# A change to a kernel

A Trainium2 kernel in raw Bass for eight cores. Each change is traced through the code before it is run; then its result is given, and at the end why.

## The inputs

From the reference program:

~~~python
kernel_name = 'mk_prb_d1_jaxref_4096_f13b20'
def setup_inputs(seed: int = 0):
    np.random.seed(seed)
    _w = jnp.asarray
    def _L0_attn_setup():
        import jax, jax.numpy as jnp
        import numpy as np
        B, S, D = (1, 2048, 4096)
        H = 32
        QL = 1536
        KVL = 512
        DN = 128
        DR = 64
        DV = 128
        BASE = 10000.0
        FACTOR = 40.0
        BFAST, BSLOW = (32.0, 1.0)
        OLD_CTX = 4096.0
        MSCALE = 1.0
        def _yarn_inv_freq():
            freqs = 1.0 / BASE ** (jnp.arange(0, DR, 2, dtype=jnp.float32) / DR)
            wavelengths = 2.0 * jnp.pi / freqs
            ramp = jnp.clip((wavelengths / OLD_CTX - BSLOW) / (BFAST - BSLOW), 0.0, 1.0)
            scale = 1.0 - ramp + ramp * FACTOR
            return (freqs / scale, MSCALE)
        def _apply_rope(x, inv_freq, mscale):
            seq = x.shape[-2]
            pos = jnp.arange(seq, dtype=jnp.float32)
            f = jnp.concatenate([pos[:, None] * inv_freq[None, :]] * 2, axis=-1)
            cos = jnp.cos(f) * mscale
            sin = jnp.sin(f) * mscale
            half = DR // 2
            x1, x2 = (x[..., :half], x[..., half:])
            c1, c2 = (cos[:, :half], cos[:, half:])
            s2 = sin[:, half:]
            return jnp.concatenate([x1 * c1 - x2 * s2, x1 * s2 + x2 * c2], axis=-1)
        key = jax.random.key(seed)
        ks = jax.random.split(key, 10)
        def glorot(k, shape):
            lim = np.sqrt(6.0 / (shape[0] + shape[1])).astype(np.float32)
            return jax.random.uniform(k, shape, jnp.float32, -lim, lim)
        return {'hidden_states': jax.random.normal(ks[0], (B, S, D), jnp.float32), 'w_q_down': glorot(ks[1], (D, QL)), 'w_q_up_nope': glorot(ks[2], (QL, H * DN)), 'w_q_up_rope': glorot(ks[3], (QL, H * DR)), 'w_kv_down': glorot(ks[4], (D, KVL)), 'w_k_rope': glorot(ks[5], (D, DR)), 'w_uk': glorot(ks[6], (H * DN, KVL)), 'w_uv': glorot(ks[7], (H * DV, KVL)), 'w_out': glorot(ks[8], (H * DV, D))}
    _L0_attn_in = _L0_attn_setup()
    def _L0_ffn_setup():
        import jax, jax.numpy as jnp
        import numpy as np
        BATCH, SEQ, D = (2, 2048, 4096)
        K, TOPK, RANK = (64, 16, 16)
        ALPHA = 32.0
        SCALING = ALPHA / RANK
        key = jax.random.key(seed)
        k1, k2, k3, k4 = jax.random.split(key, 4)
        x = jax.random.normal(k1, (BATCH, SEQ, D), dtype=jnp.float32)
        A = jax.random.normal(k2, (K, RANK, D), dtype=jnp.float32) * 0.02
        B = jax.random.normal(k3, (K, D, RANK), dtype=jnp.float32) * 0.02
        Wr = jax.random.normal(k4, (K, D), dtype=jnp.float32) * 0.02
        return {'x': x, 'A': A, 'B': B, 'Wr': Wr}
    _L0_ffn_in = _L0_ffn_setup()
    _d = {
        "L0_attn_hidden_states": _L0_attn_in["hidden_states"],
        "L0_attn_w_q_down": _L0_attn_in["w_q_down"],
        "L0_attn_w_q_up_nope": _L0_attn_in["w_q_up_nope"],
        "L0_attn_w_q_up_rope": _L0_attn_in["w_q_up_rope"],
        "L0_attn_w_kv_down": _L0_attn_in["w_kv_down"],
        "L0_attn_w_k_rope": _L0_attn_in["w_k_rope"],
        "L0_attn_w_uk": _L0_attn_in["w_uk"],
        "L0_attn_w_uv": _L0_attn_in["w_uv"],
        "L0_attn_w_out": _L0_attn_in["w_out"],
        "L0_ffn_A": _L0_ffn_in["A"],
        "L0_ffn_B": _L0_ffn_in["B"],
        "L0_ffn_Wr": _L0_ffn_in["Wr"],
    }
    _x0 = _d["L0_attn_hidden_states"]
    _d["L0_attn_hidden_states"] = jax.random.normal(jax.random.fold_in(jax.random.key(seed), 1), (2, 4096, 4096), dtype=_x0.dtype)
    del _x0
    return _d
~~~

## The kernel

This version passes the check below. Parts that the changes do not touch are left out, as marked.

~~~python
import math
from contextlib import ExitStack
import numpy as np
import ml_dtypes
import concourse.bass as bass
import concourse.mybir as mybir
from concourse.bass_utils import run_bass_kernel_spmd
BF16 = mybir.dt.bfloat16
F32 = mybir.dt.float32
ALU = mybir.AluOpType
ACT = mybir.ActivationFunctionType
AX = mybir.AxisListType.X
B_, S_, D_ = 2, 4096, 4096
H_, QL_, KVL_, DN_, DR_, DV_ = 32, 1536, 512, 128, 64, 128
NE_, RK_ = 64, 16
NTOK = 1024
SCALE = 1.0 / math.sqrt(float(DN_ + DR_))
NEG_BIG = -1.0e9
EPS = 1e-5
bf16 = ml_dtypes.bfloat16
def view3(t_ap, inner):
    n = t_ap.shape[1] // inner
    return t_ap.rearrange("p (c j) -> p c j", c=n)
def build_nc():
    nc = bass.Bass("TRN2", target_bir_lowering=False)
    def din(name, shape, dtype=F32):
        return nc.dram_tensor(name, list(shape), dtype, kind="ExternalInput").ap()
    XKV = din("xkv", (S_, D_))
    XOWN = din("xown", (NTOK, D_))
    WQD = din("wqd", (12, 128, 4096))
    WQN = din("wqn", (32, 128, 1536))
    WQR = din("wqr", (2, 128, 12288))
    WKVC = din("wkvc", (128, 32, 576))
    WUKT = din("wukT", (H_, 128, 512))
    WUVP = din("wuvP", (H_ // 2, 128, 1024))
    WOUT = din("wout", (32, 128, 4096))
    A2 = din("a2", (8, 128, 4096))
    B2 = din("b2", (8, 128, 4096))
    WRT = din("wrt", (128, 2048))
    C_IDB = din("c_idb", (128, 128), BF16)
    C_IDF = din("c_idf", (128, 128), F32)
    C_MASK = din("c_mask", (128, 512), BF16)
    COSQ = din("cosq", (NTOK, DR_))
    SINQ = din("sinq", (NTOK, DR_))
    COSK = din("cosk", (S_, DR_))
    SINK = din("sink", (S_, DR_))
    QNS = nc.dram_tensor("qnope_scr", [128, H_, NTOK], BF16, kind="Internal").ap()
    QRS = nc.dram_tensor("qrope_scr", [128, 16, NTOK], BF16, kind="Internal").ap()
    HGS = nc.dram_tensor("hg_scr", [128, 8, NTOK], BF16, kind="Internal").ap()
    ATS = nc.dram_tensor("attn_scr", [128, H_, NTOK], BF16, kind="Internal").ap()
    WKVCC = nc.dram_tensor("wkvc_c", [128, 18432], BF16, kind="Internal").ap()
    OUT = nc.dram_tensor("out_own", [NTOK, D_], F32, kind="ExternalOutput").ap()
    es = ExitStack()
    with es:
        def sem(name):
            return es.enter_context(nc.semaphore(name))
        def sbuf(name, shape, dtype):
            return es.enter_context(nc.sbuf_tensor(name, list(shape), dtype))
        idb = sbuf("idb", (128, 128), BF16)
        idf = sbuf("idf", (128, 128), F32)
        mask2 = sbuf("mask2", (128, 512), BF16)
        stats = sbuf("stats", (128, 48), F32)
        top16 = sbuf("top16", (128, 16), F32)
# ... lines 64 to 73 left out
        ST = {}
# ... lines 75 to 80 left out
        SB_BYTES = 204800
        big = sbuf("big", (128, SB_BYTES), mybir.dt.uint8)
        def at(name, shape, dtype, off):
            nbytes = int(np.prod(shape[1:])) * mybir.dt.size(dtype)
            assert off % 32 == 0 and off + nbytes <= SB_BYTES, (name, off, nbytes)
            return nc.alloc_sbuf_tensor_at(name, list(shape), dtype,
                                           offset=nc.lookup_mloc(big).addr + off)
        xnfmB = at("xnfmB", (128, 32768), BF16, 0)
# ... lines 89 to 116 left out
        ckvfm = at("ckvfm", (128, 16384), BF16, 96256)
        krp = at("krp", (128, 2048), BF16, 129024)
        kh = [at(f"kh{i}", (128, 4096), BF16, 8192 * i) for i in range(2)]
        vv = [at(f"vv{i}", (128, 8192), BF16, 16384 + 16384 * i) for i in range(2)]
        probs = [at(f"probs{i}", (128, 1024), BF16, 49152 + 2048 * i) for i in range(20)]
        qn = [at(f"qn{i}", (128, 1024), BF16, 90112 + 2048 * i) for i in range(2)]
        wukb = [at(f"wukb{i}", (128, 512), BF16, 94208 + 1024 * i) for i in range(2)]
        probsT = [at(f"probsT{i}", (128, 8192), BF16, 133120 + 16384 * i) for i in range(2)]
        qr = [at(f"qr{i}", (128, 1024), BF16, 165888 + 2048 * i) for i in range(2)]
        wuvb = [at(f"wuvb{i}", (128, 1024), BF16, 169984 + 2048 * i) for i in range(2)]
        attnstg = [at(f"attnstg{i}", (128, 1024), BF16, 174080 + 2048 * i) for i in range(2)]
# ... lines 128 to 132 left out
        ps = [es.enter_context(nc.psum_tensor(f"ps{i}", [128, 1024], F32))
              for i in range(4)]
        def bank(i):
            return ps[i // 2][:, (i % 2) * 512:(i % 2) * 512 + 512]
        def bankb(i):
            return ps[i // 2][:].bitcast(BF16)[:, (i % 2) * 1024:(i % 2) * 1024 + 1024]
        def pair(i):
            return ps[i][:]
        c_in = sem("c_in")
        stage = sem("stage")
# ... lines 143 to 176 left out
        def R(nm, slot):
            return ST[nm + ("Z" if slot else "")]
        def stage_end(e, k):
            e.drain().then_inc(stage, 1)
            e.wait_ge(stage, 5 * k)
# ... lines 182 to 187 left out
        groups = ([("cq", i) for i in range(12)] + [("rt", 0)]
                  + [("h", i) for i in range(8)] + [("qn", i) for i in range(32)])
        NG = len(groups)
        ev_v, ev_s, stg_n = [], [], []
        nv = ns = nst = 0
        for kind, i in groups:
            by_v = kind in ("rt", "h") or i % 2 == 0
            nv += by_v
            ns += not by_v
            ev_v.append(nv if by_v else None)
            ev_s.append(None if by_v else ns)
            stg_n.append(nst if kind in ("h", "qn") else None)
            nst += kind in ("h", "qn")
        head_units = []
        for p in (3, 2, 1, 0):
            for u in range(p + 1):
                for qt in (2 * p + 1, 2 * p):
                    head_units.append((p, qt, u, 2 * u, min(2, qt + 1 - 2 * u)))
        NU = len(head_units)
        NT = H_ * NU
# ... lines 208 to 210 left out
        n_first = len(jobs)
        job_at = {}
        K_AT = (0, 1, 2, 3, 5, 6, 7, 9)
        V_AT = (11, 12, 13, 14, 15, 16, 17, 18)
        for tick in range(NT + 11):
            h, j = divmod(tick, NU)
            job = None
            if j in (4, 8, 10) and h:
# ... lines 219 to 225 left out
            if job:
                job_at[tick] = len(jobs)
                jobs.append(job)
        BY_DVE = (4, 8, 10, 13, 19)
        job_tick = {n: t for t, n in job_at.items()}
        jv, js, ready = {}, {}, {}
        nv = ns = 0
        for n, job in enumerate(jobs):
            by_v = n % 2 == 0 if n < n_first else job_tick[n] % NU in BY_DVE
            if by_v:
                nv += 1
                jv[n] = nv
            else:
                ns += 1
                js[n] = ns
# ... lines 241 to 253 left out
        def sp_ln_load(e, st, ch, src):
            s = lnsem[st]
            sl = ch % 2
            if ch >= 2:
                e.wait_ge(s["xn"], ch - 1)
                e.wait_ge(s["sq"], ch - 1)
            e.dma_start(out=xbuf[sl][:, 0:2048], in_=src[:, 0:2048]).then_inc(s[f"x{sl}"], 16)
            e.dma_start(out=xbuf[sl][:, 2048:4096], in_=src[:, 2048:4096]).then_inc(s[f"x{sl}"], 16)
        def dve_ln_sum(e, st, ch):
            s = lnsem[st]
            sl = ch % 2
            e.wait_ge(s[f"x{sl}"], 32 * (ch // 2 + 1))
            e.drain()
            e.reduce_sum(R("xsum", sl), xbuf[sl][:, 0:2048], AX)
# ... lines 268 to 306 left out
        def act_ln_rstd(e, st, ch):
            s = lnsem[st]
            sl = ch % 2
            e.wait_ge(s["var"], ch + 1)
            if ch >= 2:
                e.wait_ge(s["xn"], ch - 1)
            e.drain()
            e.activation(R("lnv", sl), R("varv", sl), ACT.Ln)
            e.drain()
            e.activation(R("rstd", sl), R("lnv", sl), ACT.Exp,
                         scale=-0.5).then_inc(s["rstd"], 1)
        def pe_ln_trans(e, st, ch, banks):
            s = lnsem[st]
            nb = len(banks)
            e.wait_ge(s["xn"], ch + 1)
            for gi in range(4):
                bk = banks[gi % nb]
                done = ch * 2 + gi // 2 + 1 - nb // 2
                if done > 0:
                    e.wait_ge(s["tcv"] if gi % 2 == 0 else s["tcs"], done)
                for k in range(8):
                    dc = gi * 8 + k
                    t = e.transpose(bankb(bk)[:, k * 128:(k + 1) * 128],
                                    xn_tm[ch % 2][:, dc * 128:(dc + 1) * 128], idb[:])
                t.then_inc(s["tr"], 1)
        def dve_ln_copy(e, st, ch, banks, slab3, col):
            s = lnsem[st]
            for gi in (0, 2):
                e.wait_ge(s["tr"], 4 * ch + gi + 1)
                e.tensor_copy(slab3[:, gi * 8:(gi + 1) * 8, col:col + 128],
                              view3(bankb(banks[gi % len(banks)]), 128)).then_inc(s["tcv"], 1)
        def act_ln_copy(e, st, ch, banks, slab3, col):
            s = lnsem[st]
            for gi in (1, 3):
                e.wait_ge(s["tr"], 4 * ch + gi + 1)
                e.copy(slab3[:, gi * 8:(gi + 1) * 8, col:col + 128],
                       view3(bankb(banks[gi % len(banks)]), 128)).then_inc(s["tcs"], 1)
        OB = (4, 5, 6, 7)
        KBK = (6, 7)
        def pe_group(e, n):
# ... lines 347 to 349 left out
            if n >= 2:
                if ev_v[n - 2] is not None:
                    e.wait_ge(g_ev_v, ev_v[n - 2])
                else:
                    e.wait_ge(g_ev_s, ev_s[n - 2])
            nk = 12 if kind == "qn" else 32
            src = cq3 if kind == "qn" else xnfmB3
            wid = 64 if kind == "rt" else 128
            if (kind, i) == ("qn", 0):
                e.wait_ge(g_ev_s, 6)
            for dc in range(nk):
# ... lines 361 to 366 left out
        def pool_group_load(e, n):
# ... lines 368 to 375 left out
            elif kind == "h":
                e.dma_start(out=wbuf[sl][:], in_=A2[i]).then_inc(w_in[sl], 16)
            else:
                e.dma_start(out=wbuf[sl][:, 0:1536], in_=WQN[i]).then_inc(w_in[sl], 16)
        def dve_group_copy(e, n):
# ... lines 381 to 385 left out
            elif kind == "rt":
                e.tensor_copy(routf[:], pair(sl)[0:64, :]).then_inc(g_ev_v, 1)
            else:
                ss = stg_n[n] % 2
                if stg_n[n] >= 2:
                    e.wait_ge(stg_out[ss], 16 * (stg_n[n] // 2))
                if kind == "h":
                    e.wait_ge(gd_in, 16)
                    e.tensor_tensor(qn_stg[ss][:], pair(sl), gdup[:], ALU.mult).then_inc(g_ev_v, 1)
                else:
                    e.tensor_scalar(qn_stg[ss][:], pair(sl), SCALE, None, ALU.mult).then_inc(g_ev_v, 1)
        def act_group_copy(e, n):
            kind, i = groups[n]
            sl = n % 2
            e.wait_ge(g_mm, n + 1)
            if kind == "cq":
                e.copy(cq3[:, i, :], pair(sl)).then_inc(g_ev_s, 1)
            else:
                ss = stg_n[n] % 2
                if stg_n[n] >= 2:
                    e.wait_ge(stg_out[ss], 16 * (stg_n[n] // 2))
                e.mul(qn_stg[ss][:], pair(sl), SCALE).then_inc(g_ev_s, 1)
        def sp_group_store(e, n):
            kind, i = groups[n]
            ss = stg_n[n] % 2
            if ev_v[n] is not None:
                e.wait_ge(g_ev_v, ev_v[n])
            else:
                e.wait_ge(g_ev_s, ev_s[n])
            e.dma_start(out=(HGS if kind == "h" else QNS)[:, i, :],
                        in_=qn_stg[ss][:]).then_inc(stg_out[ss], 16)
        def pe_gate(e):
            e.wait_ge(g_ev_v, ev_v[12])
            for tc in range(8):
                if tc:
                    e.wait_ge(rt_v, 2 * tc)
                e.transpose(bank(4)[:, 0:64], routf[0:64, tc * 128:(tc + 1) * 128],
                            idf[0:64, 0:64]).then_inc(rt_tr, 1)
                e.wait_ge(rt_g, tc + 1)
                e.transpose(bank(5)[0:64, 0:128], rtm[:], idf[:]).then_inc(rt_tr, 1)
# ... lines 426 to 428 left out
                e.tensor_copy(rtm[:], bank(4)[:, 0:64])
                e.drain()
                e.max(top16[:, 0:8], rtm[:])
                e.drain()
                e.match_replace(gtmp[:], top16[:, 0:8], rtm[:], -3e38)
                e.drain()
                e.max(top16[:, 8:16], gtmp[:])
                e.drain()
                e.tensor_scalar(ST["negm16"], top16[:, 0:1], -1.0, None,
                                ALU.mult).then_inc(rt_v, 1)
                e.wait_ge(rt_s, tc + 1)
                e.reciprocal(ST["linv16"], ST["l16"])
                e.tensor_scalar(gtmp[:], rtm[:], top16[:, 15:16], None, ALU.is_ge)
                e.drain()
                e.tensor_scalar(ST["scl2"], ST["linv16"], 2.0, None, ALU.mult)
                e.tensor_mul(rtm[:], efb[:], gtmp[:])
                e.drain()
                e.tensor_scalar(rtm[:], rtm[:], ST["scl2"], None, ALU.mult).then_inc(rt_g, 1)
                e.wait_ge(rt_tr, 2 * tc + 2)
                e.tensor_copy(gdup[0:64, tc * 128:(tc + 1) * 128],
                              bank(5)[0:64, 0:128]).then_inc(rt_v, 1)
        def act_gate(e):
            for tc in range(8):
                e.wait_ge(rt_v, 2 * tc + 1)
                e.activation(top16e[:], top16[:], ACT.Exp, bias=ST["negm16"],
                             accum_out=ST["l16"])
                e.drain()
                e.activation(efb[:], rtm[:], ACT.Exp, bias=ST["negm16"]).then_inc(rt_s, 1)
        def pe_rope(e):
            e.wait_ge(wqr_in, 128)
            for tc in range(8):
                tsl = tc % 2
                for drt in range(4):
                    if tc:
                        e.wait_ge(rq_v, 4 * (tc - 1) + drt + 1)
                    for qc in range(12):
                        m = e.matmul(bank(drt), cq3[:, qc, tc * 128:(tc + 1) * 128],
                                     view3(wqrb[:], 2048)[:, qc, drt * 512:(drt + 1) * 512],
                                     start=(qc == 0), stop=(qc == 11))
                    m.then_inc(rq_mm, 1)
                for gi in range(4):
                    bk = 4 + gi % 2
                    e.wait_ge(rq_v, 4 * tc + gi + 1)
                    done = 2 * tc + gi // 2
                    if done:
                        e.wait_ge(rq_cv if gi % 2 == 0 else rq_cs, done)
                    for k in range(4):
                        fc = gi * 4 + k
                        t = e.transpose(bankb(bk)[:, k * 128:(k + 1) * 128],
                                        qro_tm[tsl][:, fc * 128:(fc + 1) * 128], idb[:])
                    t.then_inc(rq_tr, 1)
        def dve_rope(e):
            for tc in range(8):
                tsl = tc % 2
                e.wait_ge(rq_tab[tsl], 32 * (tc // 2 + 1))
                for drt in range(4):
                    e.wait_ge(rq_mm, 4 * tc + drt + 1)
                    if tc >= 2:
                        e.wait_ge(rq_tr, 4 * (tc - 1))
                    pb3 = view3(bank(drt), 64)
                    ct = ctab[tsl][:].unsqueeze(1).broadcast_to([128, 8, 64])
                    slo = stab[tsl][:, 0:32].unsqueeze(1).broadcast_to([128, 8, 32])
                    shi = stab[tsl][:, 32:64].unsqueeze(1).broadcast_to([128, 8, 32])
                    e.drain()
                    e.tensor_tensor(view3(tba[:], 64), pb3, ct, ALU.mult)
                    e.tensor_tensor(view3(tbb[:], 64)[:, :, 0:32], pb3[:, :, 32:64], slo, ALU.mult)
                    e.tensor_tensor(view3(tbb[:], 64)[:, :, 32:64], pb3[:, :, 0:32], shi, ALU.mult)
                    e.drain()
                    e.tensor_add(qro_tm[tsl][:, drt * 512:(drt + 1) * 512],
                                 tba[:], tbb[:]).then_inc(rq_v, 1)
                for gi in (0, 2):
                    k = 4 * tc + gi
                    e.wait_ge(rq_tr, k + 1)
                    if k >= 2:
                        e.wait_ge(rq_out[0], 16 * (k // 2))
                    e.tensor_copy(tr_stg[0][:], bankb(4)[:, 0:512]).then_inc(rq_cv, 1)
        def act_rope(e):
            for tc in range(8):
                for gi in (1, 3):
                    k = 4 * tc + gi
                    e.wait_ge(rq_tr, k + 1)
                    if k >= 2:
                        e.wait_ge(rq_out[1], 16 * (k // 2))
                    e.copy(tr_stg[1][:], bankb(5)[:, 0:512]).then_inc(rq_cs, 1)
        def sp_rope_tab(e, tc):
            tsl = tc % 2
            if tc >= 2:
                e.wait_ge(rq_v, 4 * (tc - 1))
            e.dma_start(out=ctab[tsl][:], in_=COSQ[tc * 128:(tc + 1) * 128, :]).then_inc(rq_tab[tsl], 16)
            e.dma_start(out=stab[tsl][:], in_=SINQ[tc * 128:(tc + 1) * 128, :]).then_inc(rq_tab[tsl], 16)
        def sp_rope(e):
            sp_rope_tab(e, 0)
            for tc in range(8):
                if tc < 7:
                    sp_rope_tab(e, tc + 1)
                for gi in range(4):
                    e.wait_ge(rq_cv if gi % 2 == 0 else rq_cs, 2 * tc + gi // 2 + 1)
                    e.dma_start(out=QRS[:, gi * 4:(gi + 1) * 4, tc * 128:(tc + 1) * 128],
                                in_=view3(tr_stg[gi % 2][:], 128)).then_inc(rq_out[gi % 2], 16)
        def pe_kv(e, t):
            if t == 0:
                e.wait_ge(wkv_in, 32)
            e.wait_ge(lnsem["k"]["tcv"], 4 * (t + 1))
            e.wait_ge(lnsem["k"]["tcs"], 4 * (t + 1))
            if t:
                e.wait_ge(kv_e0, t)
                e.wait_ge(kv_e1, t)
                e.wait_ge(kv_kr, t)
            for dc in range(32):
                for rc in range(4):
                    e.matmul(bank(rc)[:, 0:256],
                             view3(wkvcb[:], 576)[:, dc, rc * 128:(rc + 1) * 128],
                             slab3P[t % 2][:, dc, :], start=(dc == 0), stop=(dc == 31))
                m = e.matmul(bank(4)[0:64, 0:256], view3(wkvcb[:], 576)[:, dc, 512:576],
                             slab3P[t % 2][:, dc, :], start=(dc == 0), stop=(dc == 31))
            m.then_inc(kv_mm, 1)
        def pe_kv_kt(e, t):
            e.wait_ge(kv_kr, t + 1)
            if t:
                e.wait_ge(kv_krd, t)
            for i4 in range(2):
                m = e.transpose(bank(5)[:, i4 * 64:(i4 + 1) * 64],
                                krraw[0:64, i4 * 128:(i4 + 1) * 128], idf[0:64, 0:64])
            m.then_inc(kv_kt, 1)
        def pe_kv_back(e, t):
            e.wait_ge(kv_rope, t + 1)
            for i4 in range(2):
                m = e.transpose(bankb(5)[0:64, i4 * 128:(i4 + 1) * 128],
                                krtm2[t % 2][:, i4 * 64:(i4 + 1) * 64], idb[:])
            m.then_inc(kv_kb, 1)
        def dve_kv_post(e, t):
            tsl = t % 2
            e.wait_ge(kv_mm, t + 1)
            e.tensor_copy(ckvfm3[:, 0:2, t * 256:(t + 1) * 256],
                          view3(pair(0), 512)[:, :, 0:256]).then_inc(kv_e0, 1)
            e.wait_ge(kv_kt, t + 1)
            e.tensor_copy(krf32[:], bank(5)[:, 0:128]).then_inc(kv_krf, 1)
            e.wait_ge(kv_tab[tsl], 32 * (t // 2 + 1))
            if t >= 2:
                e.wait_ge(kv_kb, t - 1)
            for i4 in range(2):
                pbk = krf32[:, i4 * 64:(i4 + 1) * 64]
                ct = view3(ktabc[tsl][:, 0:128], 64)[:, i4, :]
                slo = view3(ktabs[tsl][:, 0:128], 64)[:, i4, 0:32]
                shi = view3(ktabs[tsl][:, 0:128], 64)[:, i4, 32:64]
                e.drain()
                e.tensor_tensor(krtA[:], pbk, ct, ALU.mult)
                e.tensor_tensor(krtB[:, 0:32], pbk[:, 32:64], slo, ALU.mult)
                e.tensor_tensor(krtB[:, 32:64], pbk[:, 0:32], shi, ALU.mult)
                e.drain()
                m = e.tensor_add(krtm2[tsl][:, i4 * 64:(i4 + 1) * 64], krtA[:], krtB[:])
            m.then_inc(kv_rope, 1)
        def act_kv_post(e, t):
            e.wait_ge(kv_mm, t + 1)
            e.copy(ckvfm3[:, 2:4, t * 256:(t + 1) * 256],
                   view3(pair(1), 512)[:, :, 0:256]).then_inc(kv_e1, 1)
            if t:
                e.wait_ge(kv_kt, t)
            e.copy(krraw[0:64, 0:256], bank(4)[0:64, 0:256]).then_inc(kv_kr, 1)
        def act_kv_back(e, t):
            e.wait_ge(kv_kb, t + 1)
            blk = t // 2
            dst = (krp if blk % 2 == 0 else krodd)[0:64, (blk // 2) * 512 + (t % 2) * 256:]
            e.copy(dst[:, 0:256], bankb(5)[0:64, 0:256]).then_inc(kv_krd, 1)
        def sp_kv_tab(e, t):
            tsl = t % 2
            if t >= 2:
                e.wait_ge(kv_rope, t - 1)
            e.dma_start(out=view3(ktabc[tsl][:, 0:128], 64),
                        in_=COSK[t * 256:(t + 1) * 256, :].rearrange("(i p) j -> p i j", p=128)
                        ).then_inc(kv_tab[tsl], 16)
            e.dma_start(out=view3(ktabs[tsl][:, 0:128], 64),
                        in_=SINK[t * 256:(t + 1) * 256, :].rearrange("(i p) j -> p i j", p=128)
                        ).then_inc(kv_tab[tsl], 16)
        def cols(t, K, n):
            s4 = K % 4
            return t[:, s4 * 8:(s4 + 1) * 8].rearrange("p (t u) -> p t u", t=2)[:, :, 0:n]
        def col(t, K, qt, u):
            c0 = (K % 4) * 8 + (qt % 2) * 4 + u
            return t[:, c0:c0 + 1]
        def two(t, K):
            return t[:, (K % 4) * 2:(K % 4) * 2 + 2]
        def spair(k):
            return ps[k % 3][:]
        def wait_copied(e, job):
            nv, ns = ready[job]
            if nv:
                e.wait_ge(a_evv, nv)
            if ns:
                e.wait_ge(a_evs, ns)
        def pe_unit(e, k):
            h, j = divmod(k, NU)
            p, qt, u, b0, nb = head_units[j]
            if j == 0:
                e.wait_ge(qn_in[h % 2], 48 * (h // 2 + 1))
            if qt == 7:
                wait_copied(e, ("K", h, b0 + nb - 1))
            if k >= 3:
                e.wait_ge(a_ex, k - 2)
            pp = spair(k)
            for b in range(nb):
                e.matmul(pp[:, b * 512:(b + 1) * 512], qn[h % 2][:, qt * 128:(qt + 1) * 128],
                         kh[h % 2][:, (b0 + b) * 512:(b0 + b + 1) * 512], start=True, stop=False)
            if b0 + nb == qt + 1:
                e.matmul(pp[:, (nb - 1) * 512:nb * 512], idb[:], mask2[:], start=False, stop=False)
            for b in range(nb):
                hb = 64 * b
                m = e.matmul(pp[:, b * 512:(b + 1) * 512],
                             qr[h % 2][hb:hb + 64, qt * 128:(qt + 1) * 128],
                             krp[hb:hb + 64, (b0 // 2) * 512:(b0 // 2 + 1) * 512],
                             start=False, stop=True)
            m.then_inc(a_sc, 1)
        def pe_job(e, n):
            kind, h, i = jobs[n]
            bk = bank(6 + n % 2)
            if n >= 2:
                if n - 2 in jv:
                    e.wait_ge(a_evv, jv[n - 2])
                else:
                    e.wait_ge(a_evs, js[n - 2])
            if kind == "K":
                if i == 0:
                    e.wait_ge(wuk_in[h % 2], 16 * (h // 2 + 1))
                for rc in range(4):
                    m = e.matmul(bk, wukb[h % 2][:, rc * 128:(rc + 1) * 128],
                                 ckvfm3[:, rc, i * 512:(i + 1) * 512],
                                 start=(rc == 0), stop=(rc == 3))
            elif kind == "V":
                if i == 0:
                    e.wait_ge(wuv_in[h % 2], 16 * (h // 2 + 1))
                for x in range(2):
                    t = 2 * i + x
                    for rc in range(4):
                        m = e.matmul(bk[:, x * 256:(x + 1) * 256],
                                     ckvfm3[:, rc, t * 128:(t + 1) * 128],
                                     wuvb[h % 2][:, rc * 256:(rc + 1) * 256],
                                     start=(rc == 0), stop=(rc == 3))
            else:
                K = 4 * h + pair_of[i]
                if i == 3:
                    wait_copied(e, ("V", h // 2, 15))
                e.wait_ge(pt_in[K % 2], 16 * pt_n[(h, i)])
                v3 = view3(vv[(h // 2) % 2][:], 256)
                p3 = view3(probsT[K % 2][:], 256)
                nt = 8 * i + 8
                for t in range(nt):
                    c0 = 0 if t < nt - 4 else 128
                    m = e.matmul(bk[:, c0:256], v3[:, t, (h % 2) * 128:(h % 2) * 128 + 128],
                                 p3[:, t, c0:256], start=(t == 0), stop=(t == nt - 1))
            m.then_inc(a_job, 1)
        def job_copy(e, n, by_v):
            kind, h, i = jobs[n]
            bk = bank(6 + n % 2)
            if kind == "K":
                dst = kh[h % 2][:, i * 512:(i + 1) * 512]
            elif kind == "V":
                dst = vv[h % 2][:, i * 512:(i + 1) * 512]
            else:
                dst = attnstg[h % 2][:, i * 256:(i + 1) * 256]
                bk = bk[:, 0:256]
                if i == 3 and h >= 2:
                    e.wait_ge(at_out[h % 2], 16 * (h // 2))
            e.wait_ge(a_job, n + 1)
            if by_v:
                e.tensor_copy(dst, bk).then_inc(a_evv, 1)
            else:
                e.copy(dst, bk).then_inc(a_evs, 1)
        def pe_attention(e):
            for n in range(n_first):
                pe_job(e, n)
            for tick in range(NT + 11):
                if tick < NT:
                    pe_unit(e, tick)
                if tick in job_at:
                    pe_job(e, job_at[tick])
        def dve_unit(e, k):
            h, j = divmod(k, NU)
            p, qt, u, b0, nb = head_units[j]
            K = 4 * h + pair_of[p]
            pp = spair(k)[:, 0:512 * nb]
            e.wait_ge(a_sc, k + 1)
            e.reduce_max(col(nm, K, qt, u), pp, AX, negate=True).then_inc(a_mx, 1)
        def dve_pair_min(e, K, p):
            n = p + 1
            e.drain()
            e.tensor_reduce(two(nmin, K), cols(nm, K, n), AX, ALU.min)
            e.drain()
            e.tensor_tensor(cols(dfm, K, n), cols(nm, K, n),
                            two(nmin, K).unsqueeze(2).broadcast_to([128, 2, n]),
                            ALU.subtract).then_inc(a_st, 1)
        def dve_pair_scale(e, K, p):
            n = p + 1
            h = K // 4
            if p == 0:
                e.wait_ge(a_ex, (h + 1) * NU)
                e.reciprocal(cols(gsc, K, 1), cols(lg, K, 1))
            else:
                e.wait_ge(a_fx, 3 * h + pair_of[p] + 1)
                e.tensor_tensor(cols(flg, K, n), cols(fac, K, n), cols(lg, K, n), ALU.mult)
                e.drain()
                e.tensor_reduce(two(lsum, K), cols(flg, K, n), AX, ALU.add)
                e.drain()
                e.reciprocal(two(linv, K), two(lsum, K))
                e.drain()
                e.tensor_tensor(cols(gsc, K, n), cols(fac, K, n),
                                two(linv, K).unsqueeze(2).broadcast_to([128, 2, n]),
                                ALU.mult)
        def dve_probs_scale(e, k):
            h, j = divmod(k, NU)
            p, qt, u, b0, nb = head_units[j]
            K = 4 * h + pair_of[p]
            if u == 0 and qt % 2 == 1:
                e.drain()
            e.tensor_scalar(probs[j][:, 0:512 * nb], probs[j][:, 0:512 * nb],
                            col(gsc, K, qt, u), None, ALU.mult).then_inc(a_ps, 1)
        def dve_attention(e):
            for n in range(n_first):
                if n in jv:
                    job_copy(e, n, True)
            for tick in range(NT + 12):
                h, j = divmod(tick, NU)
                if tick < NT:
                    dve_unit(e, tick)
                    if j in pair_end and pair_end[j]:
                        dve_pair_min(e, 4 * h + pair_of[pair_end[j]], pair_end[j])
                hb, jb = divmod(tick - 1, NU)
                if 0 <= tick - 1 < NT and jb in pair_end:
                    dve_pair_scale(e, 4 * hb + pair_of[pair_end[jb]], pair_end[jb])
                if tick >= 9 and tick - 9 < NT:
                    dve_probs_scale(e, tick - 9)
                if tick - 1 in job_at and job_at[tick - 1] in jv:
                    job_copy(e, job_at[tick - 1], True)
        def act_attention(e):
            for n in range(n_first):
                if n in js:
                    job_copy(e, n, False)
            for tick in range(NT + 12):
                if tick - 1 in job_at and job_at[tick - 1] in js:
                    job_copy(e, job_at[tick - 1], False)
                if tick >= NT:
                    continue
                h, j = divmod(tick, NU)
                p, qt, u, b0, nb = head_units[j]
                K = 4 * h + pair_of[p]
                if u == 0 and qt % 2 == 1 and h:
                    e.wait_ge(pt_in[K % 2], 16 * pt_n[(h - 1, p)])
                e.wait_ge(a_mx, tick + 1)
                e.activation(probs[j][:, 0:512 * nb], spair(tick)[:, 0:512 * nb], ACT.Exp,
                             bias=col(nm, K, qt, u),
                             accum_out=col(lg, K, qt, u)).then_inc(a_ex, 1)
                if j in pair_end and pair_end[j]:
                    e.wait_ge(a_st, 3 * h + pair_of[p] + 1)
                    e.activation(cols(fac, K, p + 1), cols(dfm, K, p + 1), ACT.Exp,
                                 scale=-1.0).then_inc(a_fx, 1)
        def pool_attention(e):
            for i in range(2):
                e.dma_start(out=wukb[i][:], in_=WUKT[i]).then_inc(wuk_in[i], 16)
                e.dma_start(out=wuvb[i][:], in_=WUVP[i]).then_inc(wuv_in[i], 16)
            for h in range(H_):
                if h + 2 < H_:
                    e.wait_ge(a_job, job_no[("K", h, 7)] + 1)
                    e.dma_start(out=wukb[h % 2][:], in_=WUKT[h + 2]).then_inc(wuk_in[h % 2], 16)
                    if h % 2 == 0 and h // 2 + 2 < H_ // 2:
                        hp = h // 2
                        e.wait_ge(a_job, job_no[("V", hp, 15)] + 1)
                        e.dma_start(out=wuvb[hp % 2][:], in_=WUVP[hp + 2]).then_inc(wuv_in[hp % 2], 16)
        def sp_head_load(e, h):
            s = h % 2
            if h >= 2:
                e.wait_ge(a_sc, (h - 1) * NU)
            r0 = 64 * (h % 2)
            e.dma_start(out=qn[s][:], in_=QNS[:, h, :]).then_inc(qn_in[s], 16)
            for hb in (0, 64):
                e.dma_start(out=qr[s][hb:hb + 64, :],
                            in_=QRS[r0:r0 + 64, h // 2, :]).then_inc(qn_in[s], 16)
        def sp_head_out(e, h):
            wait_copied(e, ("P", h, 0))
            e.dma_start(out=ATS[:, h, :], in_=attnstg[h % 2][:]).then_inc(at_out[h % 2], 16)
        def sp_attention(e):
            sp_head_load(e, 0)
            for k in range(NT):
                h, j = divmod(k, NU)
                p, qt, u, b0, nb = head_units[j]
                K = 4 * h + pair_of[p]
                if j == 0 and h + 1 < H_:
                    sp_head_load(e, h + 1)
                if u == 0 and qt % 2 == 1 and K >= 2:
                    h2, p2 = divmod(K - 2, 4)
                    e.wait_ge(a_job, job_no[("P", h2, 3 - p2)] + 1)
                e.wait_ge(a_ps, k + 1)
                e.dma_start_transpose(
                    out=view3(probsT[K % 2][:], 256)[:, 8 * u:8 * u + 4 * nb,
                                                     (qt % 2) * 128:(qt % 2) * 128 + 128],
                    in_=probs[j][:, 0:512 * nb]).then_inc(pt_in[K % 2], 16)
                if j == 7 and h:
                    sp_head_out(e, h - 1)
            sp_head_out(e, H_ - 1)
            e.wait_ge(at_out[0], 256)
            e.wait_ge(at_out[1], 256)
        def pool_out(e):
            for s in range(8):
                for c in range(5):
                    q = 5 * s + c
                    if q >= 8:
                        sd, cd = divmod(q - 8, 5)
                        if cd == 4:
                            e.wait_ge(u_mm, 8 * (sd + 1))
                        else:
                            e.wait_ge(u_ch, 4 * sd + cd + 1)
                    e.dma_start(out=wob[q % 8][:],
                                in_=WOUT[4 * s + c] if c < 4 else B2[s]).then_inc(wo_in[q % 8], 16)
        def pe_out(e):
            for s in range(8):
                for c in range(5):
                    q = 5 * s + c
                    if s == 0:
                        if c < 4:
                            e.wait_ge(cat_in[c], 16)
                        else:
                            e.wait_ge(hg_in, 16)
                    e.wait_ge(wo_in[q % 8], 16 * (q // 8 + 1))
                    for t in range(8):
                        if c == 0 and s:
                            e.wait_ge(u_add, 8 * (s - 1) + t + 1)
                        for i in range(8):
                            src = attn3[:, 8 * c + i, :] if c < 4 else hg3[:, i, :]
                            m = e.matmul(bank(t), src[:, t * 128:(t + 1) * 128],
                                         wob[q % 8][:, i * 512:(i + 1) * 512],
                                         start=(c == 0 and i == 0), stop=(c == 4 and i == 7))
                        if c == 4:
                            m.then_inc(u_mm, 1)
                    if c < 4:
                        m.then_inc(u_ch, 1)
        def dve_out(e):
            for n in range(64):
                s, t = divmod(n, 8)
                e.wait_ge(xd_in[n % 4], 16 * (n // 4 + 1))
                if n >= 4:
                    e.wait_ge(u_out[n % 4], 16 * (n // 4))
                e.wait_ge(u_mm, n + 1)
                e.tensor_tensor(outbf[n % 4][:], bank(t), xdb[n % 4][:], ALU.add).then_inc(u_add, 1)
        def sp_out_load(e, n):
            s, t = divmod(n, 8)
            if n >= 4:
                e.wait_ge(u_add, n - 3)
            e.dma_start(out=xdb[n % 4][:], in_=XOWN[t * 128:(t + 1) * 128,
                                                    s * 512:(s + 1) * 512]).then_inc(xd_in[n % 4], 16)
        def sp_out(e):
            for c in range(4):
                e.dma_start(out=attn3[:, 8 * c:8 * c + 8, :],
                            in_=ATS[:, 8 * c:8 * c + 8, :]).then_inc(cat_in[c], 16)
            e.dma_start(out=hg3, in_=HGS[:, :, :]).then_inc(hg_in, 16)
            for n in range(4):
                sp_out_load(e, n)
            for n in range(64):
                s, t = divmod(n, 8)
                e.wait_ge(u_add, n + 1)
                e.dma_start(out=OUT[t * 128:(t + 1) * 128, s * 512:(s + 1) * 512],
                            in_=outbf[n % 4][:]).then_inc(u_out[n % 4], 16)
                if n + 4 < 64:
                    sp_out_load(e, n + 4)
            for i in range(4):
                e.wait_ge(u_out[i], 256)
        with nc.Block() as blk:
            @blk.tensor
            def _(e):
                e.wait_ge(c_in, 48)
                for ch in range(8):
                    pe_ln_trans(e, "o", ch, OB)
                e.wait_ge(lnsem["o"]["tcv"], 16)
                e.wait_ge(lnsem["o"]["tcs"], 16)
                for n in range(NG):
                    pe_group(e, n)
                    if groups[n][0] == "rt":
                        pe_gate(e)
# ... lines 904 to 989 left out
            def _(e):
                for n in range(NG):
                    pool_group_load(e, n)
                    kind, i = groups[n]
                    if kind == "qn" and i % 4 == 3:
                        j = i // 4
                        if j == 0:
# ... lines 997 to 1008 left out
            def _(e):
                e.dma_start(out=idb[:], in_=C_IDB[:]).then_inc(c_in, 16)
                e.dma_start(out=idf[:], in_=C_IDF[:]).then_inc(c_in, 16)
                e.dma_start(out=mask2[:], in_=C_MASK[:]).then_inc(c_in, 16)
                for ch in range(8):
                    sp_ln_load(e, "o", ch, XOWN[ch * 128:(ch + 1) * 128, :])
                e.wait_ge(rt_v, 16)
                e.dma_start(out=gdup[64:128, :], in_=gdup[0:64, :]).then_inc(gd_in, 16)
                for n in range(NG):
                    if groups[n][0] in ("h", "qn"):
                        sp_group_store(e, n)
                sp_rope(e)
# ... lines 1021 to 1033 left out
                e.wait_ge(kv_krd, 16)
                e.dma_start(out=krp[64:128, :], in_=krodd[:]).then_inc(kd_in, 16)
                e.wait_ge(kd_in, 16)
                stage_end(e, 2)
                sp_attention(e)
                stage_end(e, 3)
                sp_out(e)
    return nc
def _host_tables():
    DRh = DR_ // 2
# ... lines 1044 to 1054 left out
    sin_signed[:, :DRh] = -sin[:, :DRh]
    return cos, sin_signed
def _core_rows(c):
    g = c % 4
    return np.concatenate([np.arange((4 * d + g) * 128, (4 * d + g) * 128 + 128)
                           for d in range(8)])
def kernel(L0_attn_hidden_states, L0_attn_w_q_down, L0_attn_w_q_up_nope,
# ... lines 1062 to 1096 left out
    cos, sin_s = _host_tables()
    idb = np.eye(128, dtype=bf16)
    idf = np.eye(128, dtype=np.float32)
    nc = build_nc()
    in_maps = []
    for c in range(8):
# ... lines 1103 to 1107 left out
        in_maps.append({
# ... lines 1109 to 1112 left out
            "a2": A2, "b2": B2, "wrt": wrt,
            "c_idb": idb, "c_idf": idf, "c_mask": np.ascontiguousarray(mask.astype(bf16)),
            "cosq": np.ascontiguousarray((cos[rows] * SCALE).astype(np.float32)),
            "sinq": np.ascontiguousarray((sin_s[rows] * SCALE).astype(np.float32)),
# ... lines 1117 to 1121 left out
    for c in range(8):
        out[c // 4, _core_rows(c), :] = res.results[c]["out_own"]
    return out
~~~

## The check

Each version is built for the chip and then run in the instruction-level simulator with its race detector on. The run must end, and the outputs must be finite and agree with the reference within bounds. A version can fail by a data race, a semaphore race, a deadlock, NaN or inf, wrong values, a read of memory that it has not written, or a refusal by the build. The simulator fills memory that was never written with NaN and refuses most reads of bytes that still belong to an earlier tile.

## Change 1, to the kernel above

~~~diff
--- before.py
+++ after.py
@@ -626,17 +626,31 @@
             if k >= 3:
                 e.wait_ge(a_ex, k - 2)
             pp = spair(k)
-            for b in range(nb):
-                e.matmul(pp[:, b * 512:(b + 1) * 512], qn[h % 2][:, qt * 128:(qt + 1) * 128],
-                         kh[h % 2][:, (b0 + b) * 512:(b0 + b + 1) * 512], start=True, stop=False)
-            if b0 + nb == qt + 1:
-                e.matmul(pp[:, (nb - 1) * 512:nb * 512], idb[:], mask2[:], start=False, stop=False)
-            for b in range(nb):
-                hb = 64 * b
-                m = e.matmul(pp[:, b * 512:(b + 1) * 512],
-                             qr[h % 2][hb:hb + 64, qt * 128:(qt + 1) * 128],
-                             krp[hb:hb + 64, (b0 // 2) * 512:(b0 // 2 + 1) * 512],
-                             start=False, stop=True)
+            def nope():
+                for b in range(nb):
+                    m = e.matmul(pp[:, b * 512:(b + 1) * 512], qn[h % 2][:, qt * 128:(qt + 1) * 128],
+                                 kh[h % 2][:, (b0 + b) * 512:(b0 + b + 1) * 512],
+                                 start=(k % 2 == 0), stop=(k % 2 == 1))
+                return m
+            def masked():
+                if b0 + nb == qt + 1:
+                    e.matmul(pp[:, (nb - 1) * 512:nb * 512], idb[:], mask2[:], start=False, stop=False)
+            def rope():
+                for b in range(nb):
+                    hb = 64 * b
+                    m = e.matmul(pp[:, b * 512:(b + 1) * 512],
+                                 qr[h % 2][hb:hb + 64, qt * 128:(qt + 1) * 128],
+                                 krp[hb:hb + 64, (b0 // 2) * 512:(b0 // 2 + 1) * 512],
+                                 start=(k % 2 == 1), stop=(k % 2 == 0))
+                return m
+            if k % 2 == 0:
+                nope()
+                masked()
+                m = rope()
+            else:
+                rope()
+                masked()
+                m = nope()
             m.then_inc(a_sc, 1)
         def pe_job(e, n):
             kind, h, i = jobs[n]
@@ -699,8 +713,10 @@
             for tick in range(NT + 11):
                 if tick < NT:
                     pe_unit(e, tick)
-                if tick in job_at:
-                    pe_job(e, job_at[tick])
+                if tick % 2:
+                    for tj in (tick - 1, tick):
+                        if tj in job_at:
+                            pe_job(e, job_at[tj])
         def dve_unit(e, k):
             h, j = divmod(k, NU)
             p, qt, u, b0, nb = head_units[j]
~~~

### Trace

1. The diff has two hunks.
 - `pe_unit`: the three matmul groups become `nope()`, `masked()` and `rope()`. Even `k` keeps the old order. Odd `k` runs rope, mask, nope, and `start`/`stop` follow `k % 2`. It touches `spair(k)` (ps0 to ps2), `qn`, `kh`, `qr`, `krp`, `idb`, `mask2` and the increment of `a_sc`.
 - `pe_attention`: `pe_job` is no longer issued on every tick in `job_at`. It is issued only when `tick % 2` is true, for `tick - 1` and `tick`. It touches banks 6 and 7 and `a_job`.

2. Flags in `pe_unit`, even k. For k=0 (p=3, qt=7, u=0, nb=2), nope has `start=(k % 2 == 0)` True and stop False. The mask runs only if `b0 + nb == qt + 1`; here 2 is not 8, so it is skipped. Rope has start False and stop True. This is the old code exactly.

3. Flags for odd k. Take k=1 (p=3, qt=6, u=0, nb=2): rope b=0 writes the first bank of ps1 with start True, and rope b=1 the second. Nope then adds with start False and stop True. Does rope set the bits over everything that nope later touches? Rope's output is 128 partitions by 512 columns, because lhsT has 128 columns; only the contraction is 64. The PSUM page of the Trainium skill says that a first matmul clears the bits of its whole bank on the quadrants it touches and then sets them over its output, and later ones without the flag add where the bit is set. Each bank gets exactly one start, so the sum is the same three terms. For k=7 (qt=6, u=3, b0=6, nb=min(2,1)=1), the order is rope on bank 0, mask on `pp[:, 0:512]`, nope on the same columns. The mask lands on set bits. This closes.

4. Row tiles in the odd order. Rope b=0 uses rows 0-63 and b=1 uses rows 64-127, so could two row tiles hit one bank together? `pp[:, b * 512:(b + 1) * 512]` sends them to different banks. A mask or nope on all 128 rows follows in the same bank, but its rows overlap those of the earlier rope, so the two are not disjoint row tiles. The even unit's rope b=1 next to the odd unit's rope b=0 goes to a different `spair`. Nothing found here.

5. Names and the increment. `m` in the outer scope is assigned from `rope()` or `nope()`; both return their last matmul, with nb at least 1. The Trainium skill's TensorE page says that matmuls complete in program order, so `m.then_inc(a_sc, 1)` on the last one still covers the unit. The waits on `qn_in` (48 per head covers qn and both qr halves), the K copies and `a_ex` all stand before the first matmul, so rope going first reads nothing early.

6. Second hunk, job order. At odd tick t the loop issues `job_at[t-1]` and then `job_at[t]`, so job numbers keep ascending order and `a_job` counts mean the same jobs. Tick 0's job now follows unit 1.

7. Can the delay deadlock mid-run? DVE copies `job_at[tick - 1]` at its tick t, after `dve_unit(t)`, which needs `a_sc >= t+1`; PE issues that job just after unit t. ACT copies it before exp(t). PE's unit t+1 needs `a_ex >= t-1`, that is exps 0 to t-2, which ACT reaches without the late job. `pe_job` n waits for the copy of n-2, whose tick is at most t-2 when n sits at t; that copy sits at tick t-1 or before. For the pair t=5: job 4 and job 5 are both issued after unit 5, and the copy of the job at tick 3 happens at tick 4. No cycle in the steady part.

8. Does the delay expose a buffer? `kh[(h+1) % 2]` is written after head h-1's units, now one unit later still. `probsT` reuse by SP waits on `job_no[("P", h2, 3 - p2)] + 1`, a count and not a tick. ACT waits for `pt_in` before reusing `probs[j]`. These close on counts.

9. Last trips. `NU` = 8+6+4+2 = 20 and NT = 32*20 = 640. The PE loop is `for tick in range(NT + 11)`, so ticks run 0 to 650. The jobs are built over the same range, with `if j in (4, 8, 10) and h:`. At tick 650, divmod gives h=32, j=10. Is there a job at 650? The body in lines 219-225 is left out, but the guard is true there. Further, `sp_head_out(e, H_ - 1)` needs `("P", 31, 0)`. Its pair's units are ticks 638 and 639, scaled by `dve_probs_scale(e, tick - 9)` at 647 and 648. Of the guard's late ticks 644, 648 and 650, the last is the natural home of that job, and it explains the bound of 11.

10. What PE does with it. Tick 650 is even, so `if tick % 2:` is false. Only tick 651 would issue `tj = 650`, and the range stops at 650. Ticks 644 and 648 are picked up at 645 and 649; the job at 650 is never issued. `a_job` therefore ends one short of the full count.

11. Who waits on it? DVE runs `range(NT + 12)`, up to tick 651, where `tick - 1` = 650 is in `job_at`. Since 650 % 20 = 10 is in `BY_DVE`, the job is in `jv`. `job_copy` executes `e.wait_ge(a_job, n + 1)`, with n the last job, and no instruction raises `a_job` to that value. SP then waits in `wait_copied(e, ("P", 31, 0))` and stops too. PE, ACT and Pool can reach stage 3 but `stage_end` needs 15, from all five engines. All stop, whatever the schedule.

12. Weighing. The reordered accumulation in `pe_unit` holds, and the deferral holds on every tick with a following odd tick. The dropped job at tick 650 is certain, and it leaves DVE waiting before anything reads the stale part of `attnstg`. No race or wrong value is met earlier in the printed lines. The forecast is a hang at the end of attention.

Verdict before the run: it deadlocks (chance of passing: 3 in 100).

### Result

The version deadlocked.

~~~text
DeadlockException: Deadlock detected!
simulate(): machine quiescent with 5 timeline(s) still parked — deadlock:
  Core 0: DVE is stuck at I-25361 (EventSemaphore, just before kernel.py:707): a_job (Sem162) is 639 and must be >= 640. Everything found on this core that adds to it has run; PE I-17211 (Matmult, kernel.py:690) is the last in program order.
  Core 0: ACT is stuck at I-29121 (EventSemaphore, just after kernel.py:792): stage (Sem101) is 13 and must be >= 15. DVE I-25363 (Drain, just after kernel.py:707) would add 1, but comes 2 instructions after I-25361, where DVE is stuck; 1 more instruction would add to it.
  Core 0: PL is stuck at I-29336 (EventSemaphore, just before kernel.py:854): stage (Sem101) is 13 and must be >= 15. DVE I-25363 (Drain, just after kernel.py:707) would add 1, but comes 2 instructions after I-25361, where DVE is stuck; 1 more instruction would add to it.
  Core 0: SP is stuck at I-31418 (EventSemaphore, just before kernel.py:822): a_evv (Sem163) is 169 and must be >= 170. DVE I-25362 (TensorCopy, kernel.py:707) would add 1, but comes 1 instruction after I-25361, where DVE is stuck.
  Core 0: PE is stuck at I-17213 (EventSemaphore, just before kernel.py:871): stage (Sem101) is 13 and must be >= 15. DVE I-25363 (Drain, just after kernel.py:707) would add 1, but comes 2 instructions after I-25361, where DVE is stuck; 1 more instruction would add to it.
~~~

## Trying a fix

Steps 10 and 11 found it: the job of tick 650 is the 640th, so `a_job` stays at 639 and DVE waits for 640. SP's `a_evv` 169 of 170 and the three `stage` waits at 13 of 15 follow. PE needs the odd tick 651.

~~~diff
--- before.py
+++ after.py
@@ -711,5 +711,5 @@
             for n in range(n_first):
                 pe_job(e, n)
-            for tick in range(NT + 11):
+            for tick in range(NT + 12):
                 if tick < NT:
                     pe_unit(e, tick)
~~~

At tick 651 PE issues the job of tick 650. The job table ends at 650, nothing is issued twice and no unit runs past `NT`. `a_job` then reaches 640, DVE copies, `a_evv` reaches 170 and SP goes on. The failed run had met every other job. What remains is a value fault reported only at the end, from the reordered accumulation; its flags and bank coverage held in steps 3 and 4, so that risk is small. Chance of passing: 94 in 100.

The patched version passed the check.

The run confirms the count: the job of tick 650 is issued at 651 and the kernel finishes with values in bounds; it was not run on a chip. The patch cures the fault and gives up neither the odd-tick pairing nor the reordered accumulation. Issuing the leftover job after the loop would also do, untested. The reordering ran only together with the pairing, so neither hunk is proven alone.

## Why change 1 failed

The rule comes from the code: a wait for a count that no instruction adds never ends. The debugging page of the Trainium skill lists an unsatisfiable semaphore wait among the causes of hangs, so a chip would be expected to hang too (not run). Before the change each job was issued on its own tick, the loop's last one included, so no job depended on a later tick.

The trace in hindsight. Steps 9 to 11 decided it, and the message confirms them: exactly one job is missing.

Step 7 is false where it says "`job_at[tick - 1]` at its tick t, after `dve_unit(t)`, which needs `a_sc >= t+1`; PE issues that job just after unit t". That holds only for odd t; for even t the job of odd tick t-1 is issued at t-1, after unit t-1.

Its example at t=5 is wrong too. At tick 4 `h` is 0, so `if j in (4, 8, 10) and h:` is false, and neither `K_AT` nor `V_AT` holds 4, so the printed lines place no job at tick 4. Its finding of no cycle stands.

Step 8 is too broad where it says that `kh[(h+1) % 2]` is written "now one unit later still". Only jobs of even ticks are delayed: of `K_AT`, those at 0, 2 and 6. Those at 1, 3, 5, 7 and 9 keep their own tick. Its finding stands, since no write comes earlier.

Step 9 rested on the left-out job-building lines, inferring the job at 650 from the guard and the loop bound. The results settle that doubt. The patched version retains the reordered accumulation in `pe_unit`, so the finding of steps 2 to 5 agrees with its pass.

To carry over. When per-tick work is batched into fewer ticks, compute the loop's last tick and check that the final batch is still issued before the consumer's last wait on its count.
